# A change to a kernel

A Trainium2 kernel in raw Bass. Each change is traced through the code before it is run; then its result is given, and at the end why.

## The inputs

From the reference program:

~~~python
kernel_name = 'mk_lm_tower_d2_tok_ids768_r4_8aaa90'
~~~

The reference program's inputs, by name, type and shape:

~~~text
x: int32 [8, 512]
L0_tok_wte: float32 [50257, 192]
L0_tok_W_proj: float32 [512, 192]
L0_tok_ln_w: float32 [192]
L0_tok_ln_b: float32 [192]
L0_tok_W_val: float32 [512, 192]
L0_tok_W_out: float32 [192, 512]
L0_tok_trace0: float32 [8, 64, 64]
L0_attn_W_qkv: float32 [192, 576]
L0_attn_W_proj: float32 [192, 192]
L0_attn_b_proj: float32 [192]
L0_attn_proj_mat: float32 [44, 16]
L0_ffn_phi: float32 [192, 64, 1]
L0_ffn_scale: float32 [1]
L0_ffn_w1: float32 [64, 192, 768]
L0_ffn_b1: float32 [64, 768]
L0_ffn_w2: float32 [64, 768, 192]
L0_ffn_b2: float32 [64, 192]
L1_attn_w_qkv: float32 [192, 576]
L1_attn_b_qkv: float32 [576]
L1_attn_w_proj: float32 [192, 192]
L1_attn_b_proj: float32 [192]
L1_ffn_ln1_g: float32 [192]
L1_ffn_ln1_b: float32 [192]
L1_ffn_qkv_w: float32 [192, 576]
L1_ffn_qkv_b: float32 [576]
L1_ffn_proj_w: float32 [192, 192]
L1_ffn_proj_b: float32 [192]
L1_ffn_ln2_g: float32 [192]
L1_ffn_ln2_b: float32 [192]
L1_ffn_gate_w: float32 [192, 8]
L1_ffn_w1: float32 [8, 192, 768]
L1_ffn_b1: float32 [8, 768]
L1_ffn_w2: float32 [8, 768, 192]
L1_ffn_b2: float32 [8, 192]
~~~

## The kernel

This version passes the check below. Parts that the changes do not touch are left out, as marked.

~~~python
import concourse.bass as bass
from concourse import mybir
F32 = mybir.dt.float32
BF16 = mybir.dt.bfloat16
I32 = mybir.dt.int32
U32 = mybir.dt.uint32
ALU = mybir.AluOpType
ACT = mybir.ActivationFunctionType
AX = mybir.AxisListType
RED = bass.bass_isa.ReduceOp
P = 128
B, S, D = 8, 512, 192
T = S // P
NT = B * T
DC = 96
NC = D // DC
TH, TD = 8, 64
NH, HD = 12, 16
NG, HG = 3, 4
NF = 44
# ... lines 21 to 35 left out
RW = HEAD + D
# ... lines 37 to 39 left out
H_AT, X_AT, C_AT = 0, 24576, 49152
R_AT = C_AT + 6144
E_AT = R_AT + 8 * SLOT
END = 207872
class Cut:
    def __init__(self, arena, at, end):
        self.arena, self.at, self.end = arena, at, end
# ... lines 47 to 65 left out
class Link:
    def __init__(self, eng, sem, base=0):
        self.eng, self.sem, self.base, self.n = eng, sem, base, 0
    def __call__(self, ins):
        self.n += 1
        ins.then_inc(self.sem, 1)
        self.eng.wait_ge(self.sem, self.base + self.n)
class Semaphores:
    def __init__(self):
        self.held = []
    def new(self, nc, name):
        self.held.append(nc.alloc_semaphore(name))
        return self.held[-1]
    def recycle(self, nc, keep):
        done = [s for s in self.held if s not in keep]
# ... lines 81 to 87 left out
        with nc.Block(no_gpsimd_drain=True) as block:
            @block.gpsimd
            def _(pool):
                for a, b in runs:
                    pool.sem_clear(range(a, b))
# ... lines 93 to 98 left out
        self.sem, self.per, self.credit = SEMS.new(nc, name), per, credit
    def start(self, eng):
        if self.credit:
            eng.sem_inc(self.sem, self.credit)
    def wait(self, eng, b, k):
        eng.wait_ge(self.sem, b * self.per + (k + self.credit))
# ... lines 105 to 109 left out
    link(v.scalar_tensor_tensor(out=work, in0=dm, scalar=h / 2.0, in1=dm, op0=ALU.mult, op1=ALU.mult))
# ... lines 111 to 114 left out
def setup(nc, m, io):
    m.arena_t = nc.alloc_sbuf_tensor("arena", [P, END // 4], F32)
    m.arena = m.arena_t.ap()
    m.ps = nc.alloc_psum_tensor("ps", [P, 8, 512], F32).ap()
    c = Cut(m.arena, C_AT, R_AT)
    m.H = Cut(m.arena, H_AT, X_AT)(P, [B, T, D])
    m.X = Cut(m.arena, X_AT, C_AT)(P, [B, T, D])
    m.ident = c(P, [P])
    m.identb = c(P, [P], BF16)
    m.ST = c(P, [B, T, 6])
    m.mean = c(P, [B, T])
    m.rstd = c(P, [B, T])
# ... lines 127 to 132 left out
    m.ring_first = [nc.alloc_semaphore(f"ring_part{j}_first_loaded") for j in range(RING)]
    m.ring = [nc.alloc_semaphore(f"ring_part{j}_loaded") for j in range(RING)]
# ... lines 135 to 138 left out
def embed_and_trace(nc, m, io):
# ... lines 140 to 146 left out
    WoT, Wp = w(TD, [TH, D]), w(P, [TH // 2, D])
# ... lines 148 to 153 left out
    ps = m.ps
    sem = lambda name: SEMS.new(nc, name)
    s_idx, s_w, s_lw, s_const = sem("idx_loaded"), sem("tok_weights_loaded"), sem("tok_ln_loaded"), sem("constants_set")
# ... lines 157 to 164 left out
    s_lk, s_h, s_hc, s_l3, s_sk = (sem(n) for n in (
        "embed_chain", "h_product", "h_stored", "embed_chain3", "embed_stats_chain"))
    with nc.Block(no_gpsimd_drain=True) as block:
        @block.sync
        def _(sp):
            sp.dma_start(idx, io.x.rearrange("b (p t) -> p b t", t=T)).then_inc(s_idx, 16)
            for dst, src in ((lnw, io.tok_ln_w.partition_broadcast(P)), (lnb, io.tok_ln_b.partition_broadcast(P))):
                sp.dma_start(dst, src).then_inc(s_lw, 16)
            for dst, src in ((WpT, io.tok_WpT.rearrange("(c p) n -> p c n", c=NC)),
                             (WvT, io.tok_WvT.rearrange("(c p) n -> p c n", c=NC)),
                             (WoT, io.tok_WoT.rearrange("(h p) n -> p h n", h=TH)),
                             (Wp, io.tok_W_proj.rearrange("(k p) n -> p k n", p=P)),
                             (tr0, io.tok_trace0T.rearrange("h q p -> q h p"))):
                sp.dma_start(dst, src).then_inc(s_w, 16)
# ... lines 179 to 199 left out
        def _(v):
            v.memset(QT[:, :, :, :, 0], 0.0)
            v.wait_ge(s_lw, 32)
            def stats(b):
                link = Link(v, s_sk, 8 * b - (b > 0))
# ... lines 205 to 211 left out
            def rows(b):
# ... lines 213 to 219 left out
                link = Link(v, s_lk, b * 2)
# ... lines 221 to 278 left out
        def _(pe):
# ... lines 280 to 283 left out
            def products(b, j):
# ... lines 285 to 345 left out
def layer_norm_constants(nc, m, name):
# ... lines 347 to 349 left out
    dm, work, var, mean, rstd = flat(m.wk[0]), flat(m.wk[1]), flat(m.var), flat(m.mean), flat(m.rstd)
    def vector(v):
        ln_constants(v, Link(v, s_chain), st, work, dm, mean, var)
        v.sem_inc(s_var, 1)
        v.wait_ge(s_std, 1)
        Link(v, s_chain, 6)(v.reciprocal(rstd, work))
    def scalar(act):
        act.wait_ge(s_var, 1)
        act.wait_ge(s_chain, 6)
        act.activation(work, var, ACT.Sqrt, bias=m.eps, scale=1.0 / D).then_inc(s_std, 1)
# ... lines 360 to 379 stand in the diff
    sem = lambda name: SEMS.new(nc, name)
# ... lines 381 to 402 stand in the diff
            pool.memset(zrow, 0.0).then_inc(s_zr, 1)
            pool.wait_ge(s_zr, 1)
            pool.iota(zrow.bitcast(I32).rearrange("p (h w) -> p h w", h=2)[:, :, 0], [[1, 2]], base=2 * NT * P,
                      channel_multiplier=2).then_inc(s_bd, 1)
            pool.memset(little, 1e-4)
            pool.memset(mask, 1.0).then_inc(s_mask, 1)
            pool.wait_ge(s_mask, 1)
            pool.affine_select(out=mask, in_=mask, compare_op=ALU.is_ge, fill=0.0, base=0,
                               pattern=[[-NF, 2], [0, HD]], channel_multiplier=1).then_inc(s_mask, 1)
# ... lines 412 to 459 stand in the diff
            kd.start(v)
# ... lines 461 to 515 stand in the diff
            kp.start(pe)
# ... lines 517 to 538 stand in the diff
    KVs = g3(6 * HW, [2, FH])
    vp, vc, ke, k1, kv, kvs, kvt, kvb = S1("v_product", 1, 2), S1("values_copied", 1, 2), S1("k_exp"), S1("k_exp_shifted"), \
        S1("kv_product", 1, 2), S1("kv_copied"), S1("kv_turned"), S1("kv_blocks")
    xl = [sem(f"la_k_rows{j}_loaded") for j in range(2)]
    with nc.Block(no_gpsimd_drain=True) as block:
        @block.sync
        def _(sp):
            with sp.Fori(0, B // 2) as i:
                for j in range(2):
                    b = 2 * i + j
                    prev(sp, vp, i, j)
                    sp.dma_start(XTs[j], xts[bass.ds(b, 1)].rearrange("o p c s -> (o p) c s")).then_inc(xl[j], 16)
        @block.scalar
        def _(act):
            for s in (ke, kvs):
                s.start(act)
            def exp(b):
                keys = KD[:, bass.ds(b, 1), :, :].rearrange("p o t f -> p (o t f)")
                act.activation(keys, keys, ACT.Exp, bias=nstab).then_inc(ke.sem, 1)
            def store(b, j):
                kv.wait(act, b, 1)
                kvt.wait(act, b, 0)
                act.activation(KVs, ps[0:6 * HW, 2 + 2 * j:4 + 2 * j, 0:FH], ACT.Copy).then_inc(kvs.sem, 1)
# ... lines 562 to 570 left out
        def _(v):
# ... lines 572 to 589 left out
            def batch(b, j, behind, ahead=True):
                vp.wait(v, b, 1)
                kv.wait(v, b, -1)
                v.tensor_copy(V17[j][:, :, :, 0:HD].rearrange("p (a t) h d -> p a (t h) d", a=2),
                              ps[:, 0:2, 0:2 * D].rearrange("p a (n d) -> p a n d", d=HD)).then_inc(vc.sem, 1)
                if ahead:
                    shift(b + 1)
                if behind:
                    blocks(b - 1)
# ... lines 599 to 606 left out
        def _(pe):
            for s in (vp, kv, kvt):
                s.start(pe)
            def turn(b):
                kvs.wait(pe, b, 1)
                kvb.wait(pe, b, 0)
                for a in range(6):
                    w = 6 * HW
                    ins = pe.transpose(ps[0:2 * NF, 6 + a // 3, a % 3 * w:(a % 3 + 1) * w],
                                       KVs[:, a // 3, a % 3 * 2 * NF:(a % 3 + 1) * 2 * NF], m.ident[0:w, 0:w])
                ins.then_inc(kvt.sem, 1)
            def batch(b, i, j, behind):
# ... lines 619 to 627 stand in the diff
                vc.wait(pe, b, 1)
                k1.wait(pe, b, 1)
                for t in range(T):
                    for g in range(2):
                        ins = pe.matmul(ps[0:6 * HW, 2 + 2 * j + g, 0:FH],
# ... lines 633 to 637 left out
            with pe.Fori(0, B // 2 - 1) as i:
                batch(2 * i + 1, i, 1, True)
                batch(2 * i + 2, i + 1, 0, True)
            batch(B - 1, B // 2 - 1, 1, True)
            turn(B - 1)
    g4 = Cut(m.arena, mark, END)
# ... lines 644 to 656 stand in the diff
            with sp.Fori(0, B // 2) as i:
                for j in range(2):
                    b = 2 * i + j
                    prev(sp, qp, i, j)
                    sp.dma_start(XTs[j], xts[bass.ds(b, 1)].rearrange("o p c s -> (o p) c s")).then_inc(xq[j], 16)
                    prev(sp, num, i, j)
                    sp.dma_start(KX[j].rearrange("p w a k d -> p (w a k d)"),
                                 KVA[:, bass.ds(b, 1)].rearrange("p o w a k d -> p (o w a k d)")).then_inc(xk[j], 16)
        @block.vector
        def _(v):
# ... lines 667 to 691 stand in the diff
                v.tensor_tensor(rows, ps[:, 6:8, 0:2 * D].rearrange("p a (t d) -> p a t d", t=2), rows, ALU.add
                                ).then_inc(hh.sem, 1)
                hh.wait(v, b, 1)
                for t in range(T):
# ... lines 696 to 710 stand in the diff
            batch(1, True, False)
            with v.Fori(2, B) as b:
                batch(b, True, True)
            add(B - 2)
            normalise(B - 1, 0)
            normalise(B - 1, 1)
            add(B - 1)
        @block.scalar
# ... lines 719 to 741 stand in the diff
                for a in range(6):
                    ins = pe.transpose(ps[0:2 * NF, 4 + a // 3, a % 3 * P:(a % 3 + 1) * P],
                                       QD[t % 2][:, a * 2 * NF:(a + 1) * 2 * NF], m.ident)
                ins.then_inc(qt.sem, 1)
            def read_out(b, j, half):
                if half == 0:
                    qc.wait(pe, b, T)
                    hh.wait(pe, b, 0)
                else:
                    ot.wait(pe, b, 1)
# ... lines 752 to 757 left out
                ins.then_inc(num.sem, 1)
            def project(b):
                ot.wait(pe, b, 2)
                for t in range(T):
                    to = ps[:, 6 + t // 2, t % 2 * D:(t % 2 + 1) * D]
                    pe.matmul(to, OT[:, 0, t * P:(t + 1) * P], Wp[:, 0, :], start=True, stop=False)
                    ins = pe.matmul(to, OT[0:D - P + 1, 1, t * P:(t + 1) * P], Wp[0:D - P + 1, 1, :],
                                    start=False, stop=True)
# ... lines 766 to 784 stand in the diff
            batch(0, 0, 0, False, False)
            batch(1, 0, 1, True, False)
            with pe.Fori(1, B // 2) as i:
# ... lines 788 to 795 left out
def ring_load(sp, m, io, B1, g, part):
    r = g % RING
    w = slice(0, HID + HH) if part == 0 else slice(HID + HH, EXPERT)
    done = (m.ring_first, m.ring)[part][r]
    for q in range(GE):
        sp.dma_start(m.EW[:, GE * r + q, w], io.sm_w[GE * g + q][:, w]).then_inc(done, 16)
    if part == 0:
        sp.dma_start(B1[r], io.sm_b1[GE * g:GE * g + GE, :]).then_inc(done, 16)
FIRST_LOAD, RING_LOAD = 16 * (GE + 1), 16 * GE
def soft_moe(nc, m, io):
    g1 = Cut(m.arena, X_AT, C_AT)
    g2 = Cut(m.arena, R_AT + 4 * RING * GE * EXPERT, END)
# ... lines 808 to 810 left out
    XB, XT = [g2(P, [T, D]) for _ in range(4)], g2(DC, [NC, S])
# ... lines 812 to 821 left out
    g2.at = shared
# ... lines 823 to 826 left out
    scale = m.sc[0:DC, 2:3]
    r2, nrm = m.wk[1], m.wk[2]
    ps = m.ps
    sem = lambda name: SEMS.new(nc, name)
    ln_v, ln_s = layer_norm_constants(nc, m, "sm_ln")
    s_w, s_sq, s_sum, s_nr, s_ch, s_n = (sem(f"sm_{n}") for n in (
        "weights_loaded", "phi_squared", "phi_summed", "phi_norm", "prep_chain", "row_norms"))
    with nc.Block(no_gpsimd_drain=True) as block:
        @block.sync
        def _(sp):
            sp.dma_start(phi, io.sm_phi.rearrange("(c p) n o -> p c (n o)", c=NC)).then_inc(s_w, 16)
            sp.dma_start(scale, io.sm_scale.partition_broadcast(DC)).then_inc(s_w, 16)
            sp.dma_start(b2, io.sm_b2).then_inc(s_w, 16)
# ... lines 840 to 861 left out
        def _(act):
            ln_s(act)
            act.activation(nrm, m.var, ACT.Sqrt).then_inc(s_n, 1)
            act.wait_ge(s_sum, 1)
            act.activation(phisq[:, 0, :], ps[0:DC, 0, 0:NE], ACT.Sqrt).then_inc(s_nr, 1)
        @block.tensor
        def _(pe):
            pe.wait_ge(s_sq, 1)
            pe.wait_ge(s_ch, 1)
            for c in range(NC):
                ins = pe.matmul(ps[0:DC, 0, 0:NE], ones, phisq[:, c, :], start=(c == 0), stop=(c == NC - 1))
            ins.then_inc(s_sum, 1)
    S1 = lambda n: Signal(nc, f"sm_{n}", 1, 2)
    xb, xt, xc, lg, lc, ln, dt, dn, dnc, cx, cc, ct, ctc, xs, xsc = (S1(n) for n in (
# ... lines 876 to 879 left out
    mx, ex, ce, s_lk = S1("slot_max"), S1("dispatch_exp"), S1("combine_exp"), sem("sm_chain")
    TURNED, LOGITS, LOGITS_T, DISPATCH_T, SLOTS, COMBINE_T = 0, 2, 3, 4, 5, 6
# ... lines 882 to 886 left out
    with nc.Block(no_gpsimd_drain=True) as block:
        @block.vector
        def _(v):
            for s in (xb, mx, dt, dnc, cx, cc, xsc):
                s.start(v)
            link = Link(v, s_lk)
# ... lines 893 to 955 left out
        def _(pe):
# ... lines 957 to 959 left out
            def turn(b):
                xb.wait(pe, b, 1)
                xc.wait(pe, b, 0)
                for c in range(NC):
                    for t in range(T):
                        ins = pe.transpose(ps[0:DC, TURNED + c, t * P:(t + 1) * P], XB[b % 4][:, t, c * DC:(c + 1) * DC],
                                           m.ident)
                ins.then_inc(xt.sem, 1)
# ... lines 968 to 1004 left out
        def _(sp):
            for g in range(RING):
                for part in range(2):
                    ring_load(sp, m, io, B1, g, part)
        @block.gpsimd
        def _(pool):
            pool.memset(pick, 0.0).then_inc(s_pick, 1)
            pool.wait_ge(s_pick, 1)
            pool.affine_select(out=pick, in_=pick, compare_op=ALU.not_equal, fill=1.0, base=0,
                               pattern=[[-1, GE], [0, 32]], channel_multiplier=1).then_inc(s_pick, 1)
            pool.wait_ge(s_pick, 2)
# ... lines 1016 to 1022 left out
    with nc.Block(no_gpsimd_drain=True) as block:
# ... lines 1024 to 1126 left out
def quantised_attention(nc, m, io):
    g2 = Cut(m.arena, R_AT, END)
    QF, KF = g2(P, [B, NG, S]), g2(P, [B, NG, S])
    VF = g2(P, [B, T, D])
    half = lambda a: a.rearrange("p b g s -> p b (g s)").bitcast(BF16)[:, :, NG * S:2 * NG * S].rearrange(
        "p b (g s) -> p b g s", g=NG)
# ... lines 1133 to 1139 left out
    after = g2.at
# ... lines 1141 to 1150 left out
    ps = m.ps
    sem = lambda name: SEMS.new(nc, name)
# ... lines 1153 to 1155 left out
    s_w, s_z, s_ch, s_am, s_ar, s_mg, s_tw = (sem(f"qa_{n}") for n in (
        "weights_loaded", "padding_zeroed", "prep_chain", "maxima", "maxima_of_all", "row_maxima", "w_scaled"))
    s_b, s_var, s_std, s_k, s_wk = (sem(f"qa_{n}") for n in (
        "experts_biased", "var", "std", "row_constants", "w_scales"))
    cst, yo, hh, xn = Signal(nc, "sm_combine_staged"), Signal(nc, "sm_mixed", 1, 2), \
# ... lines 1161 to 1166 left out
    with nc.Block(no_gpsimd_drain=True) as block:
# ... lines 1168 to 1285 left out
    S1 = lambda n, per=1, credit=1: Signal(nc, f"qa_{n}", per, credit)
    tm, xq, xt, xc, qk, ev, vp, vd = S1("x_scaled"), S1("x_rounded"), S1("x_turned"), S1("x_turned_copied"), \
        S1("q_k_products", 2), S1("q_k_stored", 2), S1("v_products", 2, 3), S1("v_stored", 2)
    s_lk, s_mx, s_mr = sem("qa_qkv_chain"), sem("qa_qkv_maxima"), sem("qa_qkv_maxima_of_all")
    batch_of = lambda ap, b: ap[:, bass.ds(b, 1)]
    with nc.Block(no_gpsimd_drain=True) as block:
# ... lines 1292 to 1311 left out
            def batch(b, j, ahead):
                store(b, 0)
                if ahead:
                    turned(b + 1, 1 - j)
                if ahead > 1:
                    scale(b + 2)
                store(b, 1)
# ... lines 1319 to 1369 left out
        def _(pool):
            pool.wait_ge(s_mx, 1)
            pool.partition_all_reduce(am2, am2, P, RED.max).then_inc(s_mr, 1)
# ... lines 1373 to 1376 left out
            def turn(b):
                xq.wait(pe, b, 1)
                xc.wait(pe, b, 0)
                tb = ps[0:DC, 0, :].bitcast(BF16)
                for c in range(NC):
                    for t in range(T):
                        at = c * S + t * P
                        ins = pe.transpose(tb[:, at:at + P], XQ[:, t, c * DC:(c + 1) * DC], m.identb)
                ins.then_inc(xt.sem, 1)
# ... lines 1386 to 1424 left out
    with nc.Block(no_gpsimd_drain=True) as block:
# ... lines 1426 to 1458 left out
        def _(pool):
            for j in range(2):
                pool.memset(QM[j].rearrange("p h s -> p (h s)").bitcast(F32), 0.0).then_inc(s_qz, 1)
# ... lines 1462 to 1466 left out
    s_a, s_b, s_c, s_ln, s_bp, s_bt, s_bc, s_q = (sem(f"qa_shift_{n}") for n in (
        "chain", "max", "max_of_all", "log", "parts", "turned", "copied", "rows"))
# ... lines 1469 to 1473 left out
    s_lk = sem("qa_pass1_chain")
    with nc.Block(no_gpsimd_drain=True) as block:
# ... lines 1476 to 1544 left out
    g4 = Cut(m.arena, mark, END)
# ... lines 1546 to 1548 left out
    rows = lambda a: a.rearrange("p b t h -> p (b t) h")
# ... lines 1550 to 1562 left out
    with nc.Block(no_gpsimd_drain=True) as block:
# ... lines 1564 to 1584 left out
        def _(pool):
            pool.wait_ge(s_bc, 2)
            shift_rows(pool, (2, 3), s_q2)
        @block.scalar
        def _(act):
            act.wait_ge(s_a, 2)
            act.activation(W_, rows(RS), ACT.Ln, scale=s_p).then_inc(s_ln, 1)
            act.wait_ge(s_bt, 2)
            act.activation(BT[:, 4:8, :].rearrange("p (u b) s -> p u (b s)", u=2),
                           ps[0:3 * NH, 2:4, :].bitcast(BF16), ACT.Copy).then_inc(s_bc, 1)
            for b in range(2, B):
                act.activation(TV[:, b, :], VF[:, b, :, :].rearrange("p t d -> p (t d)"), ACT.Identity, bias=magic,
                               scale=inv2[:, 2:3]).then_inc(s_vt, 1)
# ... lines 1598 to 1610 left out
        def _(sp):
            for j in range(2):
                spread(sp, j, j)
            sp.wait_ge(s_bc, 2)
            shift_rows(sp, (0, 1), s_q)
# ... lines 1616 to 1619 left out
    NU = 2 * NH
    st, pe_, rd = Signal(nc, "qa_scores_turned", NU, 3), Signal(nc, "qa_exp", NU, 3), Signal(nc, "qa_p_rounded", NU, 3)
    av, of = Signal(nc, "qa_read_out", NU, NU + 1), Signal(nc, "qa_out_stored", NG, 2)
    s_om, s_f, s_g, s_e = (sem(f"qa_{n}") for n in ("out_max", "final_max", "final_max_of_all", "final_chain"))
    with nc.Block(no_gpsimd_drain=True) as block:
        @block.sync
        def _(sp):
            with sp.Fori(1, B // 2) as i:
                for j in range(2):
                    prev(sp, av, i, j)
                    spread(sp, 2 * i + j, j)
# ... lines 1631 to 1722 left out
        def _(pool):
            pool.wait_ge(s_f, 1)
            pool.partition_all_reduce(am3, am3, P, RED.max).then_inc(s_g, 1)
    m.quantised = OF, WPb, inv3, s_out, magic, weights_end
def prev(eng, signal, i, j):
    n = signal.per
    eng.wait_ge(signal.sem, n * (2 * i + j) + (signal.credit - n))
# ... lines 1730 to 1733 left out
def routed_attention(nc, m, io):
    g2 = Cut(m.arena, R_AT, END)
    ST_ = [[g2(KR + 3, [NH, S], BF16) for _ in range(2)] for _ in range(2)]
    gx = Cut(m.arena, X_AT, C_AT)
    X, XA, XT2 = [gx(P, [T, D]) for _ in range(2)], [gx(P, [T, RW]) for _ in range(2)], gx(DC, [NC, S])
# ... lines 1739 to 1741 left out
    MB, before, allb = gx(P, [T + 1, NX], BF16), gx(P, [P], BF16), gx(P, [P], BF16)
# ... lines 1743 to 1755 left out
    MX = g2(P, [B, T, NH])
    Wp, bp = g2(P, [NG, D]), g2(P, [D])
    spare = g2(P, [1])
    mark = g2.at
    XN, XT = g2(P, [T, D]), [g2(DC + 1, [NC, S]) for _ in range(2)]
    QK = [g2(DC, [NC, S]) for _ in range(2)]
    g2.at = max(g2.at, weights_end)
    PT = [[g2(DC, [NC, S], BF16) for _ in range(3)] for _ in range(2)]
    W, gb = g2(DC + 1, [NC, 3 * D]), g2(DC, [2, NC])
# ... lines 1765 to 1768 left out
    ps, ra = m.ps, m.wk[1]
    parts = io.ra_parts
    sem = lambda name: SEMS.new(nc, name)
    s_w, s_z, s_ch, s_v4, s_s4, s_gw, s_gc, s_xo = (sem(f"ra_{n}") for n in (
        "weights_loaded", "padding_set", "norm_chain", "var_ready", "std_ready", "gate_loaded", "gate_constants",
        "ones_rows"))
    to, oq, pr, hh = Signal(nc, "qa_out_scaled", 1, 1), Signal(nc, "qa_out_rounded", 1, 1), \
        Signal(nc, "qa_projected", 1, 2), Signal(nc, "qa_stream_updated", 1, 2)
    S1 = lambda n, per=1, credit=1: Signal(nc, f"ra_{n}", per, credit)
    NU = 2 * NH
    xn, xt, xc, qp, qc, vd = S1("rows_normed"), S1("rows_turned"), S1("rows_turned_copied"), \
# ... lines 1780 to 1790 left out
        rows = slice(b * T, (b + 1) * T)
# ... lines 1792 to 1798 left out
        at = b % 2 * S + t * P
# ... lines 1800 to 1806 left out
    def load_stacks(eng, b, j, done, sides=(0, 1)):
# ... lines 1808 to 1812 left out
    with nc.Block(no_gpsimd_drain=True) as block:
# ... lines 1814 to 2046 left out
            def turn(b, c, half):
                if c == 0 and half == 0:
                    xn.wait(pe, b, 1)
                    qc.wait(pe, b, 0)
                for t in (2 * half, 2 * half + 1):
                    ins = pe.transpose(ps[0:DC, banks(b, 0) + c, t * P:(t + 1) * P], XN[:, t, c * DC:(c + 1) * DC],
                                       m.ident)
                if c == NC - 1 and half:
                    ins.then_inc(xt.sem, 1)
# ... lines 2056 to 2123 left out
    g4 = Cut(m.arena, mark, END)
    PF = [g4(P, [HG, S]) for _ in range(2)]
    OT, OS = g4(P, [NG, S]), g4(P, [NG, S])
# ... lines 2127 to 2129 left out
    os_, sh, ot, pr, xx = S1("out_copied", NG), S1("sums_placed", NG), S1("out_normalised"), \
# ... lines 2131 to 2136 left out
        "chain", "rows_scaled", "return_rows_set", "gap", "gap_exp", "tile_tables"))
# ... lines 2138 to 2144 left out
    with nc.Block(no_gpsimd_drain=True) as block:
# ... lines 2146 to 2267 left out
        def _(act):
            ex.start(act)
            def turned_copy(p, c, bank):
                gt.wait(act, p, c + 1)
                lp.wait(act, p, 0)
                act.activation(XT2[:, c, :], ps[0:DC, bank, :], ACT.Identity, bias=gb2[:, 1, c:c + 1],
                               scale=gb2[:, 0, c:c + 1]).then_inc(gc.sem, 1)
# ... lines 2275 to 2291 left out
        def _(v):
# ... lines 2293 to 2296 left out
            chain, gate = Link(v, s_l3), Link(v, s_gl)
            def add_projection(b, bank=None, last=False):
                rows, bank = X[b % 2], bank or (6 + b % 2,) * 2
# ... lines 2300 to 2420 left out
        def _(pool):
            def rstd(p):
                gv.wait(pool, p, 1)
                pool.tensor_tensor(rstd2, var2, half2, ALU.pow).then_inc(gr.sem, 1)
            def scale(p):
# ... lines 2426 to 2462 left out
    rows = io.routed_in.rearrange("(n p h) d -> n p h d", p=P, h=2)[bass.ds(at, 1)].rearrange("o p h d -> (o p) h d")
# ... lines 2464 to 2468 left out
def routed_experts(nc, m, io):
    ps, GT, WR, wl = m.ps, m.GT, m.WR, m.wl
    xd, yd = io.routed_in, io.routed_out
    sem = lambda name: SEMS.new(nc, name)
    w = m.after_rows
    two = lambda shape: [w(P, shape) for _ in range(2)]
    XM, XT, HT, YM = m.XM, two([2, TR]), two([KH, TR]), two([2, D])
# ... lines 2476 to 2479 left out
    xt, xc, hp, gl, yp, yc, yf = S2("rows_turned"), S2("rows_turned_copied"), S2("hidden", 3), S2("gelu", 3), \
        S2("out"), S2("out_copied"), S2("out_buffer_free")
    unit = lambda k: ps[:, 1 + k, 0:TR]
    with nc.Block(no_gpsimd_drain=True) as block:
# ... lines 2484 to 2593 left out
    with nc.Block(no_gpsimd_drain=True) as block:
        @block.vector
        def _(v):
            link = Link(v, s_a)
# ... lines 2598 to 2609 left out
        def _(sp):
            for b in range(B):
                for k in range(2):
                    at = (k * B + b) * S
                    sp.dma_start(Y[:, b, k, :, :], rows_of(yd[at:at + S])).then_inc(s_g[b], 16)
        @block.scalar
        def _(act):
            for b in range(B):
                act.wait_ge(s_f, b + 1)
                act.dma_start(rows_of(io.out[b]), m.H[:, b, :, :]).then_inc(s_o, 16)
# ... lines 2620 to 2626 stand in the diff
    SEMS.held.clear()
    m = Mem()
    setup(nc, m, io)
# ... lines 2630 to 2664 left out
def kernel(**inputs):
# ... lines 2666 to 2669 left out
    io, arrays = Mem(), {}
    for name, a in layouts(**{k: np.asarray(v) for k, v in inputs.items()}).items():
        arrays[f"in_{name}_dram"] = a = np.ascontiguousarray(a)
        io.__dict__[name] = nc.dram_tensor(f"in_{name}_dram", a.shape, mybir.dt.from_np(a.dtype),
                                           kind="ExternalInput").ap()
    io.out = nc.dram_tensor("out_0_dram", (B, S, D), F32, kind="ExternalOutput").ap()
# ... lines 2676 to 2678 left out
~~~

## The check

Each version is built for the chip and then run in the instruction-level simulator with its race detector on. The run must end, and the outputs must be finite and agree with the reference within bounds. A version can fail by a data race, a semaphore race, a deadlock, NaN or inf, wrong values, a read of memory that it has not written, or a refusal by the build. The simulator fills memory that was never written with NaN and refuses most reads of bytes that still belong to an earlier tile.

## Change 1, to the kernel above

~~~diff
--- before.py
+++ after.py
@@ -360,20 +360,22 @@
     return vector, scalar
 def linear_attention(nc, m, io):
     FH = 6 * NF
-    FW = D + 2 * FH
+    QW = D // 2
+    GW = QW + FH
+    R = D - P
     g1 = Cut(m.arena, X_AT, C_AT)
     g2 = Cut(m.arena, R_AT, END)
-    Wx = g2(DC, [2, NC, FW])
-    W, Wp = g2(DC, [NC, 3 * D]), g2(P, [2, D])
-    XTs = [g2(DC, [NC, S]) for _ in range(2)]
+    Wx = g2(P, [2, 3, GW])
+    W, Wp = g2(P, [2, 3 * D]), g2(P, [2, D])
+    XTs = [g2(P, [2, S]) for _ in range(2)]
     KVA = g2(2 * NF, [B, 2, 6, 2, HD])
-    dg, mq = [g2(P, [NH]) for _ in range(2)], [g2(P, [NH]) for _ in range(2)]
-    SQ = [g2(P, [D]) for _ in range(2)]
+    dg, mq = [g2(P, [NH]) for _ in range(3)], [g2(P, [NH]) for _ in range(2)]
+    SQ = [g2(P, [D]) for _ in range(3)]
     MX = g2(P, [B, T])
     mark = g2.at
     KD = g2(P, [B, T, 2 * FH])
     WT, BD = g1(DC, [4, D]), g1(DC, [FH])
-    XN = g1(P, [T, D])
+    XN = g1(P, [T, D + R])
     zrow, mask, little = g1(P, [2 * RW]), g1(2 * NF, [2, HD]), g1(P, [1])
     gmax, nstab = m.sc[:, 0:1], m.sc[:, 1:2]
     ps, xts = m.ps, io.la_xt
@@ -381,22 +383,48 @@
     S1 = lambda n, per=1, credit=1: Signal(nc, f"la_{n}", per, credit)
     ln_v, ln_s = layer_norm_constants(nc, m, "la_ln")
     s_zr = sem("la_fill_zeroed")
-    s_w, s_bd, s_wx, s_wxc, s_mask = (sem(f"la_{n}") for n in (
-        "weights_loaded", "zeros_set", "wx_ready", "wx_copied", "mask_set"))
+    s_tw, s_w, s_bd, s_wx, s_wxc, s_mask = (sem(f"la_{n}") for n in (
+        "turned_weights_loaded", "weights_loaded", "zeros_set", "wx_ready", "wx_copied", "mask_set"))
+    half_rows = lambda g: slice(R * g, R * g + R)
+    def products(pe, j, t, kind, base, done):
+        for g in range(2):
+            pe.matmul(ps[:, base + g, 0:GW], XTs[j][:, 0, t * P:(t + 1) * P], Wx[:, kind, g, :], start=True, stop=False)
+        for g in range(2):
+            rows = half_rows(g)
+            ins = pe.matmul(ps[:, base + g, 0:GW], XTs[j][rows, 1, t * P:(t + 1) * P], Wx[rows, kind, 2, :],
+                            start=False, stop=True)
+        ins.then_inc(done.sem, 1)
+    queries = lambda base: ps[:, base:base + 2, 0:QW]
+    features = lambda base: ps[:, base:base + 2, QW:GW].rearrange("p g (h f) -> p g h f", h=6)
+    by_head = lambda a: a.rearrange("p (g h) -> p g h", g=2)[:, :, :, None].to_broadcast([P, 2, 6, NF])
+    in_groups = lambda a: a.rearrange("p (g d) -> p g d", g=2)
+    summed = lambda a: a.rearrange("p (h d) -> p h d", h=NH)
+    SLOTS = (0, 2, 6)
+    xn, xt, xc, kp, kd, ks = S1("rows_normed"), S1("rows_turned"), S1("rows_turned_copied"), \
+        S1("k_products", T, T + 1), S1("k_features", T, 3), S1("k_rows_squared", T, 0)
+    s_lk, s_mx, s_gm = (sem(f"la_{n}") for n in ("k_chain", "row_max", "global_max"))
+    s_xs = [sem(f"la_turned_rows{j}_stored") for j in range(2)]
     with nc.Block(no_gpsimd_drain=True) as block:
         @block.sync
         def _(sp):
-            sp.dma_start(WT, io.la_WT[0:2 * D, :].rearrange("(s p) n -> p s n", s=4)).then_inc(s_w, 16)
+            sp.dma_start(WT, io.la_WT[0:2 * D, :].rearrange("(s p) n -> p s n", s=4)).then_inc(s_tw, 16)
             sp.wait_ge(s_bd, 1)
-            for h in range(6):
-                sp.dma_start(BD[h * HD:(h + 1) * HD, h * NF:(h + 1) * NF], io.la_projT).then_inc(s_w, 16)
-            sp.dma_start(W, io.la_W.rearrange("(c p) n -> p c n", c=NC)).then_inc(s_w, 16)
+            for h in range(3):
+                sp.dma_start(BD[h * HD:(h + 1) * HD, h * NF:(h + 1) * NF], io.la_projT).then_inc(s_tw, 16)
+            sp.dma_start(W[:, 0, :], io.la_W[0:P, :]).then_inc(s_w, 16)
+            sp.dma_start(W[0:R, 1, :], io.la_W[P:D, :]).then_inc(s_w, 16)
+            sp.dma_start(W[R:P, 1, :], io.la_W[P:D, :]).then_inc(s_w, 16)
             sp.dma_start(Wp[:, 0, :], io.la_Wproj[0:P, :]).then_inc(s_w, 16)
             sp.dma_start(Wp[0:D - P, 1, :], io.la_Wproj[P:D, :]).then_inc(s_w, 16)
             sp.dma_start(Wp[D - P:D - P + 1, 1, :], io.la_b[None, :]).then_inc(s_w, 16)
             sp.wait_ge(s_bd, 2)
             sp.dma_start(io.routed_in[NX * PART * TR:(NX * PART + 1) * TR].rearrange("(p h) d -> p (h d)", h=2),
                          zrow).then_inc(m.zero_filled, 16)
+            for b in range(B):
+                xc.wait(sp, b, 1)
+                sp.dma_start(xts[b], XTs[b % 2]).then_inc(s_xs[b % 2], 16)
+            for j in range(2):
+                sp.wait_ge(s_xs[j], 16 * (B // 2))
         @block.gpsimd
         def _(pool):
             pool.memset(BD, 0.0).then_inc(s_bd, 1)
@@ -412,48 +440,33 @@
             pool.wait_ge(s_mask, 2)
             pool.affine_select(out=mask, in_=mask, compare_op=ALU.is_ge, fill=0.0, base=NF - 1,
                                pattern=[[NF, 2], [0, HD]], channel_multiplier=-1).then_inc(s_mask, 1)
+            pool.wait_ge(s_mx, 1)
+            pool.partition_all_reduce(gmax, gmax, P, RED.max).then_inc(s_gm, 1)
         @block.scalar
         def _(act):
+            xc.start(act)
+            act.wait_ge(s_bd, 1)
+            for h in range(3, 6):
+                act.dma_start(BD[h * HD:(h + 1) * HD, h * NF:(h + 1) * NF], io.la_projT).then_inc(s_tw, 16)
             ln_s(act)
-        @block.tensor
-        def _(pe):
-            pe.wait_ge(s_w, 16 * 11)
-            for s in range(2):
-                for c in range(NC):
-                    for half in range(2):
-                        ins = pe.matmul(ps[0:DC, 4 * s + 2 * c + half, 0:FH],
-                                        WT[:, 2 * s + half, c * DC:(c + 1) * DC], BD, start=True, stop=True)
-            ins.then_inc(s_wx, 1)
-        @block.vector
-        def _(v):
-            ln_v(v)
-            v.wait_ge(s_w, 16 * 11)
-            for s in range(2):
-                v.tensor_copy(Wx[:, s, :, 0:D], W[:, :, s * D:(s + 1) * D])
-            v.wait_ge(s_wx, 1)
-            v.tensor_scalar(Wx[:, :, :, D:FW].rearrange("p s c (h f) -> p (s c) h f", h=2),
-                            ps[0:DC, 0:8, 0:FH].rearrange("p (n h) f -> p n h f", h=2), 0.5, None,
-                            ALU.mult).then_inc(s_wxc, 1)
-            v.wait_ge(s_mask, 3)
-    def products(pe, b, j, t, kind, free, done):
-        free.wait(pe, b, t - 1)
-        for at, w, bank, to in ((0, D + FH, 0, 0), (D + FH, FH, 1, D)):
-            for c in range(NC):
-                ins = pe.matmul(ps[:, 2 * (t % 2) + bank, to:to + w], XTs[j][:, c, t * P:(t + 1) * P],
-                                Wx[:, kind, c, at:at + w], start=(c == 0), stop=(c == NC - 1))
-        ins.then_inc(done.sem, 1)
-    def squared_lengths(v, link, t):
-        q = ps[:, 2 * (t % 2), 0:D]
-        link(v.tensor_copy(SQ[t % 2], q))
-        link(v.tensor_tensor(SQ[t % 2], SQ[t % 2], q, ALU.mult))
-        link(v.tensor_reduce(dg[t % 2], SQ[t % 2].rearrange("p (h d) -> p h d", h=NH), AX.X, ALU.add))
-    features = lambda t: ps[:, 2 * (t % 2):2 * (t % 2) + 2, D:D + FH].rearrange("p g (h f) -> p g h f", h=6)
-    by_head = lambda a: a.rearrange("p (g h) -> p g h", g=2)[:, :, :, None].to_broadcast([P, 2, 6, NF])
-    xn, xt, xc, kp, kd = S1("rows_normed"), S1("rows_turned"), S1("rows_turned_copied"), \
-        S1("k_products", T, T + 1), S1("k_features", T, 2)
-    s_lk, s_mx, s_gm, s_ns = (sem(f"la_{n}") for n in ("k_chain", "row_max", "global_max", "guard_ready"))
-    s_xs = [sem(f"la_turned_rows{j}_stored") for j in range(2)]
-    with nc.Block(no_gpsimd_drain=True) as block:
+            def copy(b):
+                xt.wait(act, b, 1)
+                kp.wait(act, b - 1, 0)
+                if b > 1:
+                    act.wait_ge(s_xs[b % 2], 16 * (b // 2))
+                act.activation(XTs[b % 2], ps[:, 4:6, :], ACT.Copy).then_inc(xc.sem, 1)
+            def square(b, t):
+                n = T * b + t
+                kp.wait(act, b, t + 1)
+                act.activation(in_groups(SQ[n % 3]), queries(SLOTS[n % 3]), ACT.Square).then_inc(ks.sem, 1)
+            copy(0)
+            for b in range(B):
+                square(b, 0)
+                square(b, 1)
+                if b + 1 < B:
+                    copy(b + 1)
+                square(b, 2)
+                square(b, 3)
         @block.vector
         def _(v):
             xn.start(v)
@@ -461,55 +474,44 @@
             def norm(b):
                 xt.wait(v, b, 0)
                 for t in range(T):
-                    ins = v.tensor_scalar(XN[:, t, :], m.H[:, bass.ds(b, 1), t, :].rearrange("p o d -> p (o d)"),
-                                          m.mean[:, bass.ds(b, 1), t], m.rstd[:, bass.ds(b, 1), t],
-                                          ALU.subtract, ALU.mult)
+                    for at, of in ((0, slice(0, D)), (D, slice(P, D))):
+                        w = of.stop - of.start
+                        ins = v.tensor_scalar(XN[:, t, at:at + w], m.H[:, b, t, of], m.mean[:, b, t:t + 1],
+                                              m.rstd[:, b, t:t + 1], ALU.subtract, ALU.mult)
                 ins.then_inc(xn.sem, 1)
-            def batch(b, ahead):
-                link = Link(v, s_lk, b * (3 * T))
-                for t in range(T):
+            def batch(b):
+                link = Link(v, s_lk, b * T)
+                for t in range(T):
+                    n = T * b + t
+                    seen = features(SLOTS[n % 3])
                     kp.wait(v, b, t + 1)
-                    squared_lengths(v, link, t)
-                    v.tensor_reduce(MX[:, bass.ds(b, 1), t], features(t), AX.XYZ, ALU.max)
-                    v.scalar_tensor_tensor(
-                        out=KD[:, bass.ds(b, 1), t, :].rearrange("p o (g h f) -> p (o g) h f", g=2, h=6),
-                        in0=by_head(dg[t % 2]), scalar=-0.125, in1=features(t), op0=ALU.mult, op1=ALU.add
-                        ).then_inc(kd.sem, 1)
-                    if t == 0 and ahead:
+                    v.tensor_reduce(MX[:, b, t:t + 1], seen, AX.XYZ, ALU.max)
+                    ks.wait(v, b, t + 1)
+                    link(v.tensor_reduce(dg[n % 3], summed(SQ[n % 3]), AX.X, ALU.add))
+                    v.scalar_tensor_tensor(out=KD[:, b, t, :].rearrange("p (g h f) -> p g h f", g=2, h=6),
+                                           in0=by_head(dg[n % 3]), scalar=-0.125, in1=seen, op0=ALU.mult, op1=ALU.add
+                                           ).then_inc(kd.sem, 1)
+                    if t == 0 and b + 1 < B:
                         norm(b + 1)
+            ln_v(v)
             norm(0)
-            with v.Fori(0, B - 1) as b:
-                batch(b, True)
-            batch(B - 1, False)
-            kd.wait(v, B - 1, T)
+            v.wait_ge(s_w, 16 * 6)
+            for s in range(2):
+                v.tensor_copy(Wx[:, s, 0:2, 0:QW], W[:, 0, s * D:(s + 1) * D].rearrange("p (g d) -> p g d", g=2))
+                for g in range(2):
+                    at = s * D + g * QW
+                    v.tensor_copy(Wx[half_rows(g), s, 2, 0:QW], W[half_rows(g), 1, at:at + QW])
+            v.wait_ge(s_wx, 1)
+            v.tensor_scalar(Wx[:, :, 0:2, QW:GW], ps[:, 0:4, 0:FH].rearrange("p (s g) f -> p s g f", s=2), 0.5, None,
+                            ALU.mult)
+            v.tensor_scalar(Wx[:, :, 2, QW:GW], ps[:, 6:8, 0:FH], 0.5, None, ALU.mult).then_inc(s_wxc, 1)
+            for b in range(B):
+                batch(b)
+            kd.wait(v, B - 1, T + 1)
             v.tensor_reduce(gmax, MX, AX.XY, ALU.max).then_inc(s_mx, 1)
+            v.wait_ge(s_mask, 3)
             v.wait_ge(s_gm, 1)
-            v.tensor_scalar(nstab, gmax, -1.0, None, ALU.mult).then_inc(s_ns, 1)
-        @block.gpsimd
-        def _(pool):
-            pool.wait_ge(s_mx, 1)
-            pool.partition_all_reduce(gmax, gmax, P, RED.max).then_inc(s_gm, 1)
-        @block.scalar
-        def _(act):
-            xc.start(act)
-            for j in range(2):
-                act.sem_inc(s_xs[j], 1)
-            with act.Fori(0, B // 2) as i:
-                for j in range(2):
-                    b = 2 * i + j
-                    xt.wait(act, b, 1)
-                    prev(act, kp, i, j)
-                    act.wait_ge(s_xs[j], 16 * i + 1)
-                    act.activation(XTs[j], ps[0:DC, 4:6, :], ACT.Copy).then_inc(xc.sem, 1)
-        @block.sync
-        def _(sp):
-            with sp.Fori(0, B // 2) as i:
-                for j in range(2):
-                    b = 2 * i + j
-                    xc.wait(sp, b, 1)
-                    sp.dma_start(xts[bass.ds(b, 1)].rearrange("o p c s -> (o p) c s"), XTs[j]).then_inc(s_xs[j], 16)
-            for j in range(2):
-                sp.wait_ge(s_xs[j], 16 * (B // 2) + 1)
+            v.tensor_scalar(nstab, gmax, -1.0, None, ALU.mult)
         @block.tensor
         def _(pe):
             xt.start(pe)
@@ -517,22 +519,27 @@
             def turn(b):
                 xn.wait(pe, b, 1)
                 xc.wait(pe, b, 0)
-                for c in range(NC):
+                for c in range(2):
                     for t in range(T):
-                        ins = pe.transpose(ps[0:DC, 4 + c, t * P:(t + 1) * P], XN[:, t, c * DC:(c + 1) * DC], m.ident)
+                        ins = pe.transpose(ps[:, 4 + c, t * P:(t + 1) * P], XN[:, t, c * P:(c + 1) * P], m.ident)
                 ins.then_inc(xt.sem, 1)
-            def batch(b, j, ahead):
+            turn(0)
+            pe.wait_ge(s_tw, 16 * 7)
+            for s in range(2):
+                for g in range(2):
+                    pe.matmul(ps[:, 2 * s + g, 0:FH], WT[:, 2 * s + g, 0:P], BD, start=True, stop=True)
+            for s in range(2):
+                for g in range(2):
+                    ins = pe.matmul(ps[half_rows(g), 6 + s, 0:FH], WT[:, 2 * s + g, P:D], BD, start=True, stop=True)
+            ins.then_inc(s_wx, 1)
+            pe.wait_ge(s_wxc, 1)
+            for b in range(B):
                 xc.wait(pe, b, 1)
                 for t in range(T):
-                    products(pe, b, j, t, 1, kd, kp)
-                    if t == 1 and ahead:
+                    kd.wait(pe, b, t - 2)
+                    products(pe, b % 2, t, 1, SLOTS[(T * b + t) % 3], kp)
+                    if t == 1 and b + 1 < B:
                         turn(b + 1)
-            turn(0)
-            with pe.Fori(0, B // 2 - 1) as i:
-                for j in range(2):
-                    batch(2 * i + j, j, True)
-            batch(B - 2, 0, True)
-            batch(B - 1, 1, False)
     HW = HD + 1
     g3 = Cut(m.arena, g2.at, END)
     V17 = [g3(P, [T, NH, HW]) for _ in range(2)]
@@ -619,9 +626,12 @@
                 pe.wait_ge(xl[j], 16 * (i + 1))
                 vc.wait(pe, b, 0)
                 for t in range(T):
-                    for c in range(NC):
-                        ins = pe.matmul(ps[:, t // 2, t % 2 * D:(t % 2 + 1) * D], XTs[j][:, c, t * P:(t + 1) * P],
-                                        W[:, c, 2 * D:3 * D], start=(c == 0), stop=(c == NC - 1))
+                    pe.matmul(ps[:, t // 2, t % 2 * D:(t % 2 + 1) * D], XTs[j][:, 0, t * P:(t + 1) * P],
+                              W[:, 0, 2 * D:3 * D], start=True, stop=False)
+                for t in (0, 2, 1, 3):
+                    rows = half_rows(t // 2)
+                    ins = pe.matmul(ps[:, t // 2, t % 2 * D:(t % 2 + 1) * D], XTs[j][rows, 1, t * P:(t + 1) * P],
+                                    W[rows, 1, 2 * D:3 * D], start=False, stop=True)
                 ins.then_inc(vp.sem, 1)
                 if behind:
                     turn(b - 1)
@@ -644,13 +654,15 @@
     Q1T = [g4(2 * NF, [6, S]) for _ in range(2)]
     QD = [g4(P, [2 * FH]) for _ in range(2)]
     KX = [g4(2 * NF, [2, 6, 2, HD]) for _ in range(2)]
-    RD, OT = g4(P, [S]), g4(P, [2, S])
+    RD, OT = [g4(P, [S]) for _ in range(2)], g4(P, [2, S])
     qp, qd, qe, qt, qc = S1("q_products", T, T + 1), S1("q_features", T, 2), S1("q_exp", T, 2), \
         S1("q_turned", T, 2), S1("q_turned_copied", T, 2)
     num, ot, pr, hh = S1("read_out", 2, 3), S1("normalised", 2), S1("projected"), S1("stream_updated")
-    s_qk, s_rd = sem("la_q_chain"), sem("la_reciprocal")
+    qs, ri = S1("q_rows_squared", T, 0), S1("sums_inverted", 2, 0)
+    s_qk, s_ln = sem("la_q_chain"), sem("la_sums_logarithm")
     xq = [sem(f"la_q_rows{j}_loaded") for j in range(2)]
     xk = [sem(f"la_k_v_rows{j}_loaded") for j in range(2)]
+    out_rows = lambda half: slice(0, P if half == 0 else D - P)
     with nc.Block(no_gpsimd_drain=True) as block:
         @block.sync
         def _(sp):
@@ -667,25 +679,24 @@
             for s in (qd, ot, hh):
                 s.start(v)
             v.memset(OT[D - P:D - P + 1, 1, :], 1.0)
-            def chain(b, link, t):
+            def chain(b, at, t):
                 j = t % 2
+                seen = features(2 * j)
                 qp.wait(v, b, t + 1)
-                q = ps[:, 2 * j, 0:D]
-                v.tensor_copy(SQ[j], q)
-                link(v.tensor_reduce(mq[j].rearrange("p (g h) -> p g h", g=2), features(t), AX.X, ALU.max))
-                link(v.tensor_tensor(SQ[j], SQ[j], q, ALU.mult))
-                link(v.tensor_reduce(dg[j], SQ[j].rearrange("p (h d) -> p h d", h=NH), AX.X, ALU.add))
-                link(v.scalar_tensor_tensor(out=dg[j], in0=dg[j], scalar=0.125, in1=mq[j], op0=ALU.mult,
-                                            op1=ALU.add))
+                v.tensor_reduce(mq[j].rearrange("p (g h) -> p g h", g=2), seen, AX.X, ALU.max).then_inc(s_qk, 1)
+                qs.wait(v, b, t + 1)
+                v.tensor_reduce(dg[j], summed(SQ[j]), AX.X, ALU.add).then_inc(s_qk, 1)
+                v.wait_ge(s_qk, at + (3 * t + 2))
+                v.scalar_tensor_tensor(out=dg[j], in0=dg[j], scalar=0.125, in1=mq[j], op0=ALU.mult,
+                                       op1=ALU.add).then_inc(s_qk, 1)
+                v.wait_ge(s_qk, at + (3 * t + 3))
                 qt.wait(v, b, t - 1)
-                v.tensor_tensor(QD[j].rearrange("p (g h f) -> p g h f", g=2, h=6), features(t), by_head(dg[j]),
+                v.tensor_tensor(QD[j].rearrange("p (g h f) -> p g h f", g=2, h=6), seen, by_head(dg[j]),
                                 ALU.subtract).then_inc(qd.sem, 1)
             def normalise(b, half):
-                rows = slice(0, P if half == 0 else D - P)
-                num.wait(v, b, half + 1)
-                v.reciprocal(RD[rows], ps[rows, 6, :]).then_inc(s_rd, 1)
-                v.wait_ge(s_rd, 2 * b + (half + 1))
-                v.tensor_tensor(OT[rows, half, :], ps[rows, 7, :], RD[rows], ALU.mult).then_inc(ot.sem, 1)
+                rows = out_rows(half)
+                ri.wait(v, b, half + 1)
+                v.tensor_tensor(OT[rows, half, :], ps[rows, 7, :], RD[half][rows], ALU.mult).then_inc(ot.sem, 1)
             def add(b):
                 rows = m.H[:, bass.ds(b, 1), :, :].rearrange("p o (a t) d -> p (o a) t d", t=2)
                 pr.wait(v, b, 1)
@@ -696,15 +707,15 @@
                     v.bn_stats(m.ST[:, bass.ds(b, 1), t, :].rearrange("p o k -> p (o k)"),
                                m.H[:, bass.ds(b, 1), t, :].rearrange("p o d -> p (o d)"))
             def batch(b, behind, last_behind):
-                link = Link(v, s_qk, b * (4 * T))
-                chain(b, link, 0)
+                at = b * (3 * T)
+                chain(b, at, 0)
                 if last_behind:
                     add(b - 2)
-                chain(b, link, 1)
+                chain(b, at, 1)
                 if behind:
                     normalise(b - 1, 0)
-                chain(b, link, 2)
-                chain(b, link, 3)
+                chain(b, at, 2)
+                chain(b, at, 3)
                 if behind:
                     normalise(b - 1, 1)
             batch(0, False, False)
@@ -719,23 +730,59 @@
         def _(act):
             for s in (qe, qc):
                 s.start(act)
-            with act.Fori(0, B // 2) as i:
+            act.preload_act_table_set("natural_log_exp_and_others")
+            def square(b, t):
+                qp.wait(act, b, t + 1)
+                act.activation(in_groups(SQ[t % 2]), queries(2 * (t % 2)), ACT.Square).then_inc(qs.sem, 1)
+            def exp(b, t):
+                qd.wait(act, b, t + 1)
+                act.activation(QD[t % 2], QD[t % 2], ACT.Exp).then_inc(qe.sem, 1)
+            def copy(b, j, t):
+                qt.wait(act, b, t + 1)
+                act.activation(Q1T[j][:, :, t * P:(t + 1) * P].rearrange("p (g a) q -> p g a q", g=2),
+                               ps[0:2 * NF, 4:6, 0:3 * P].rearrange("p g (a q) -> p g a q", a=3),
+                               ACT.Identity, bias=little[0:2 * NF]).then_inc(qc.sem, 1)
+            def invert(b, half):
+                rows = out_rows(half)
+                num.wait(act, b, half + 1)
+                ot.wait(act, b, half - 1)
+                act.activation(RD[half][rows], ps[rows, 6, :], ACT.Ln).then_inc(s_ln, 1)
+                act.wait_ge(s_ln, 2 * b + (half + 1))
+                act.activation(RD[half][rows], RD[half][rows], ACT.Exp, scale=-1.0).then_inc(ri.sem, 1)
+            def batch(b, j, behind):
+                square(b, 0)
+                if behind:
+                    copy(b - 1, 1 - j, 3)
+                exp(b, 0)
+                square(b, 1)
+                if behind:
+                    invert(b - 1, 0)
+                exp(b, 1)
+                num.wait(act, b, -2)
+                copy(b, j, 0)
+                square(b, 2)
+                copy(b, j, 1)
+                exp(b, 2)
+                square(b, 3)
+                exp(b, 3)
+                copy(b, j, 2)
+                if behind:
+                    invert(b - 1, 1)
+            batch(0, 0, False)
+            batch(1, 1, True)
+            with act.Fori(1, B // 2) as i:
                 for j in range(2):
-                    b = 2 * i + j
-                    prev(act, num, i, j)
-                    for t in range(T + 1):
-                        if t < T:
-                            qd.wait(act, b, t + 1)
-                            act.activation(QD[t % 2], QD[t % 2], ACT.Exp).then_inc(qe.sem, 1)
-                        if t:
-                            qt.wait(act, b, t)
-                            act.activation(Q1T[j][:, :, (t - 1) * P:t * P].rearrange("p (g a) q -> p g a q", g=2),
-                                           ps[0:2 * NF, 4:6, 0:3 * P].rearrange("p g (a q) -> p g a q", a=3),
-                                           ACT.Identity, bias=little[0:2 * NF]).then_inc(qc.sem, 1)
+                    batch(2 * i + j, j, True)
+            copy(B - 1, 1, 3)
+            invert(B - 1, 0)
+            invert(B - 1, 1)
         @block.tensor
         def _(pe):
             for s in (qp, qt, num, pr):
                 s.start(pe)
+            def q_products(b, j, t):
+                qd.wait(pe, b, t - 1)
+                products(pe, j, t, 0, 2 * (t % 2), qp)
             def turn(b, t):
                 qe.wait(pe, b, t + 1)
                 qc.wait(pe, b, t)
@@ -766,19 +813,19 @@
                 ins.then_inc(pr.sem, 1)
             def batch(b, i, j, behind, last_behind):
                 pe.wait_ge(xq[j], 16 * (i + 1))
-                products(pe, b, j, 0, 0, qd, qp)
+                q_products(b, j, 0)
                 if behind:
                     turn(b - 1, 3)
                 if last_behind:
                     project(b - 2)
-                products(pe, b, j, 1, 0, qd, qp)
+                q_products(b, j, 1)
                 if behind:
                     pe.wait_ge(xk[1 - j], 16 * (i + j))
                     read_out(b - 1, 1 - j, 0)
                 turn(b, 0)
-                products(pe, b, j, 2, 0, qd, qp)
+                q_products(b, j, 2)
                 turn(b, 1)
-                products(pe, b, j, 3, 0, qd, qp)
+                q_products(b, j, 3)
                 if behind:
                     read_out(b - 1, 1 - j, 1)
                 turn(b, 2)
@@ -2620,7 +2667,7 @@
             act.wait_ge(s_o, 16 * B)
 def kernel_program(nc, io):
     io.sm_scratch = nc.dram_tensor("sm_scratch", [NE, B, D], F32).ap()
-    io.la_xt = nc.dram_tensor("la_xt", [B, DC, NC, S], F32).ap()
+    io.la_xt = nc.dram_tensor("la_xt", [B, P, 2, S], F32).ap()
     io.ra_parts = nc.dram_tensor("ra_parts", [B, 2, 3, NC, DC, S], BF16).ap()
     io.routed_in = nc.dram_tensor("routed_in", [(NX * PART + 1) * TR, RW], F32).ap()
     io.routed_out = nc.dram_tensor("routed_out", [2 * NT * P + TR, D], F32).ap()
~~~

### Trace

1. The diff in order.
 - Set-up: Wx, W and XTs go to 128 partitions, `QW = 96`, `GW = 360`, `R = 64`. XN has 256 columns; SQ and dg have three copies.
 - New shared helpers, with `products` on banks base and base+1 and `SLOTS = (0, 2, 6)`. Signals kd (per 4, credit 3) and ks (per 4, credit 0).
 - Two blocks become one: weight DMAs (s_tw, s_w), xts stores, gpsimd reduce, scalar `copy`/`square`, vector `norm`/`batch` and the gmax tail, tensor turn, weight products and k products.
 - Value products: full-row matmuls, then half-row matmuls in order 0, 2, 1, 3.
 - q pass: ACT takes squares and reciprocals (qs, ri, s_ln), with two RD buffers.
 - la_xt has shape [B, 128, 2, S].

2. Duplicated rows. XN columns 0:192 are H and 192:256 repeat H[128:192]. Transpose c=1 takes columns 128:256, so XTs[:, 1] holds channels 128:192 in partitions 0:64 and again in 64:128. W chunk 1 is loaded into both halves by `W[0:R, 1, :]` and `W[R:P, 1, :]`. Every Wx entry is written: chunk 0 for g = 0, 1, chunk 2 by halves, and feature columns from banks 0-3 and 6-7. No unwritten read appears here.

3. Load counts. s_tw has 1 + 3 + 3 = 7 DMAs and PE waits 16 * 7. s_w has 6 and v waits 16 * 6. Both wait for the full total, so sharing one semaphore is harmless.

4. k slots. Signal.wait asks for b*per + k + credit. `kd.wait(pe, b, t - 2)` asks for 4b + t + 1. With credit 3 that needs 4b + t - 2 increments, so before product n the consumer of n-3 is done. For n = 0, 1, 2 the credit covers it: asks of 1, 2, 3 are met at once. At n = 3 the ask is 4, which needs the scalar_tensor_tensor of n = 0; slot 0 is then free. The square of n = 0 is also done, since v passed `ks.wait` before that instruction.

5. SQ and dg. Square n waits for kp of n, which follows kd of n-3, which follows the dg reduction of n-3 through `link`. SQ[n % 3] is free by then. s_lk counts `b * T` per batch, one link per tile, which is consistent.

6. XTs reuse. `kp.wait(act, b - 1, 0)` asks 4b + 1, credit 5, so 4b - 4 products are done, which is all of b-2. The store wait is 16 * (b // 2): for b = 2 it is 16, the store of b = 0; for b = 7 it is 48, the stores of 1, 3, 5. Closed by those two waits.

7. Does the tail of the vector stream count correctly? The line was `kd.wait(v, B - 1, T)` with credit 2: 28 + 4 + 2 = 34, and the total was 2 + 32 = 34, exact. It is now `kd.wait(v, B - 1, T + 1)` with credit 3: 28 + 5 + 3 = 36.

8. What can kd reach? `kd.start(v)` adds 3. The only printed increment is the scalar_tensor_tensor in `batch`, once per tile: 8 * 4 = 32. The total is 35. The convention is confirmed by `kp.wait(v, 0, 1)`, which asks 1 + 5 = 6, credit 5 plus one product. The credit is already added inside `wait`, so k = T means all four tiles and k = T + 1 names a fifth that does not exist.

9. Could another engine raise kd? The tensor, scalar, sync and gpsimd streams of this block only wait on it or do not name it. The vector engine itself stands at the wait, so nothing after it can supply the 36th. The following `tensor_reduce(gmax...)` never issues, s_mx stays 0, gpsimd sits at `pool.wait_ge(s_mx, 1)`, and the block does not end. This holds on every schedule.

10. Does anything stop earlier? First trip: norm(0), turn(0), copy(0), weight products, Wx copies, s_wxc, then products. norm(b+1) after tile 0 feeds turn(b+1) after product 1, and copy(b+1) follows square(b, 1). Product 3 waits for tile 0's consumer, which needs square(b, 0) only. No cycle occurs before the tail.

11. Same-bank reads: `square` on ACT and the max reduction on DVE both wait for the same kp and read one bank pair unordered. The Trainium skill's PSUM page says even read against read by two engines on one bank and quadrant collides. Both are reads of disjoint columns, so whether the race detector reports it is not shown by the code.

12. Value products: t = 0 and t = 1 both open with start=True in bank 0, in columns 0:192 and 192:384, before either half-row matmul. By the PSUM page of the Trainium skill, the second start clears the written bits of the whole bank, so t = 0's half-row matmul overwrites its partial sum. Tile 2 suffers likewise in bank 1. On a chip that would give wrong values, but this block comes after the stalled one.

13. q pass, briefly: `num.wait(act, b, -2)` asks 2b + 1, meaning read-outs through b-2 are done before Q1T[j] is rewritten. RD[half] is guarded by `ot.wait(act, b, half - 1)`. ACT's copy 2 needs turn 2, after read_out(b-1, 1), whose ot comes from invert(b-1, 0), issued earlier. No cycle shows.

14. Ranking. The kd wait of 36 against a maximum of 35 is certain and stalls the run at the end of the k pass. The cleared written bits are a later fault that would not be reached; the ACT/DVE shared-bank reads come sooner, but only possibly count. The forecast is a hang on the vector queue at `kd.wait(v, B - 1, T + 1)`.

Verdict before the run: it deadlocks (chance of passing: 3 in 100).

### Result

The version failed with a data race.

~~~text
PsumBankConflict: PSUM bank conflict (core 0): Activation READ(ps) and the earlier DVE READ(ps) both use PSUM bank 0, partitions 0-31, and nothing orders them: the earlier instruction is DVE instruction #207 and engine Activation is only synchronized with DVE instructions through #206.
Prior Instruction I-1183 : DVE TensorReduce wait:S[la_k_products]>=6 out=[dt.float32@arena_set+23296:[[51968, 128], [1, 1]]] in=[dt.float32@ps_set+96:[[4096, 128], [512, 2], [44, 6], [1, 44]]] op=AluOpType.max axis=AxisListType.XYZ 
Current Instruction I-1053 : ACT Activation wait:S[la_k_products]>=6 out=[dt.float32@arena_set+22720:[[51968, 128], [1, 192]]] in=[dt.float32@ps_set:[[4096, 128], [512, 2], [1, 96]], 0, 1, 0] func=ActivationFunctionType.Square  update:S[la_k_rows_squared]++1
~~~

## Trying a fix

Step 11 found this: Activation's Square and DVE's max both wait only for la_k_products >= 6, then read bank 0. DVE must wait for the square first, in `chain` too. Steps 7 and 12 found the 36-count wait and the cleared bits, also mended.

~~~diff
--- before.py
+++ after.py
@@ -486,6 +486,6 @@
                     seen = features(SLOTS[n % 3])
                     kp.wait(v, b, t + 1)
+                    ks.wait(v, b, t + 1)
                     v.tensor_reduce(MX[:, b, t:t + 1], seen, AX.XYZ, ALU.max)
-                    ks.wait(v, b, t + 1)
                     link(v.tensor_reduce(dg[n % 3], summed(SQ[n % 3]), AX.X, ALU.add))
                     v.scalar_tensor_tensor(out=KD[:, b, t, :].rearrange("p (g h f) -> p g h f", g=2, h=6),
@@ -508,5 +508,5 @@
             for b in range(B):
                 batch(b)
-            kd.wait(v, B - 1, T + 1)
+            kd.wait(v, B - 1, T)
             v.tensor_reduce(gmax, MX, AX.XY, ALU.max).then_inc(s_mx, 1)
             v.wait_ge(s_mask, 3)
@@ -626,11 +626,12 @@
                 pe.wait_ge(xl[j], 16 * (i + 1))
                 vc.wait(pe, b, 0)
-                for t in range(T):
-                    pe.matmul(ps[:, t // 2, t % 2 * D:(t % 2 + 1) * D], XTs[j][:, 0, t * P:(t + 1) * P],
-                              W[:, 0, 2 * D:3 * D], start=True, stop=False)
-                for t in (0, 2, 1, 3):
-                    rows = half_rows(t // 2)
-                    ins = pe.matmul(ps[:, t // 2, t % 2 * D:(t % 2 + 1) * D], XTs[j][rows, 1, t * P:(t + 1) * P],
-                                    W[rows, 1, 2 * D:3 * D], start=False, stop=True)
+                for pair in ((0, 2), (1, 3)):
+                    for t in pair:
+                        pe.matmul(ps[:, t // 2, t % 2 * D:(t % 2 + 1) * D], XTs[j][:, 0, t * P:(t + 1) * P],
+                                  W[:, 0, 2 * D:3 * D], start=True, stop=False)
+                    for t in pair:
+                        rows = half_rows(t // 2)
+                        ins = pe.matmul(ps[:, t // 2, t % 2 * D:(t % 2 + 1) * D], XTs[j][rows, 1, t * P:(t + 1) * P],
+                                        W[rows, 1, 2 * D:3 * D], start=False, stop=True)
                 ins.then_inc(vp.sem, 1)
                 if behind:
@@ -684,6 +685,6 @@
                 seen = features(2 * j)
                 qp.wait(v, b, t + 1)
+                qs.wait(v, b, t + 1)
                 v.tensor_reduce(mq[j].rearrange("p (g h) -> p g h", g=2), seen, AX.X, ALU.max).then_inc(s_qk, 1)
-                qs.wait(v, b, t + 1)
                 v.tensor_reduce(dg[j], summed(SQ[j]), AX.X, ALU.add).then_inc(s_qk, 1)
                 v.wait_ge(s_qk, at + (3 * t + 2))
~~~

Each DVE read of a query or key bank pair now follows its square, and the next product there already waits for DVE. No cycle arises, because DVE needed the same square one instruction later. The kd wait becomes 28 + 4 + 3 = 35, the attainable total. Value groups close before their bank opens another. Remaining risk lies in the reordered q pass and in left-out lines, which the first fault hid. Chance of passing: 79 in 100.

The patched version passed the check.

The pass bears out the order square, then reduction, and shows no second fault behind it; the patched version was not run on a chip. The patch cures the fault and gives up the overlap of each tile's square with its max reduction. The kept `kp.wait` and `qp.wait` in front of the moved waits are now redundant. The hunks in `chain`, the tail wait and the value products were not tested alone.

## Why change 1 failed

The message supplies the checker's rule: two engines on one PSUM bank and quadrant must be ordered, reads included. Before the change `squared_lengths` and the reductions all ran on the vector queue, so no second engine read these banks.

A chip would be harmed too where the reads overlap: the Trainium skill's PSUM page measures ScalarE-read with VectorE-read raising PSUM_COLLISION on 20 of 20 executes, disjoint columns included, with mostly wrong data for the readers.

The trace in hindsight. Step 11 found the exact pair and then let it go: "Both are reads of disjoint columns, so whether the race detector reports it is not shown by the code". The PSUM page it had just cited speaks of the chip, not of the detector, but by it disjoint columns of one bank still collide, and the check lists data races, so an unordered pair was to be counted as a fault. Step 14 then ranked it as "only possibly" counting, although no line orders the two reads. It also comes at tile 0, ahead of the tail wait on which the verdict rested.

Step 13 looked at the q pass and missed the twin, `qp.wait(v, b, t + 1)` against `qp.wait(act, b, t + 1)`.

The hang of steps 7 to 9 recounts correctly, 36 asked against 3 + 32 = 35, but no run reached it; the patched version has `kd.wait(v, B - 1, T)`, which asks 35. Step 12's cleared bits were not reached either. The patched version closes tiles 0 and 2 before tiles 1 and 3 open in the same banks, so that fault is gone too.

To carry over. When a change moves one of two accesses to the same PSUM bank and quadrant, reads included, to another engine, check that semaphores order the two accesses: waits on the same producer value give no order, and disjoint columns or read-only access do not excuse it.
